# A change to a kernel

A Trainium2 kernel in raw Bass. Each change is traced through the code before it is run; then its result is given, and at the end why.

## The inputs

From the reference program:

~~~python
kernel_name = 'mk_adaln_attn_ffn_d1_seqx_r4_6756a5'
~~~

The reference program's inputs, by name, type and shape:

~~~text
x: float32 [64, 64, 512]
itok_B_0_7: int32 [64]
fside_8xS_0: float32 [8, 64]
itok_B_1_198: int32 [64]
L0_cond_weights: float32 [8, 64, 64]
L0_attn_Wq: float32 [512, 512]
L0_attn_Wk: float32 [512, 512]
L0_attn_Wv: float32 [512, 512]
L0_attn_Wo: float32 [512, 512]
L0_cond2_weights: float32 [200, 64, 64]
L0_ffn_w_up: float32 [1024, 512]
L0_ffn_w_down: float32 [512, 1024]
~~~

## The kernel

This version passes the check below. Parts that the changes do not touch are left out, as marked.

~~~python
from contextlib import ExitStack
import concourse.bass as bass
from concourse import mybir
ALU = mybir.AluOpType
ACT = mybir.ActivationFunctionType
AX = mybir.AxisListType
F32 = mybir.dt.float32
F32R = mybir.dt.float32r
BF16 = mybir.dt.bfloat16
I32 = mybir.dt.int32
RADD = bass.bass_isa.ReduceOp.add
P = 128
B, T, D = 64, 64, 512
H, DH = 16, 32
FF = 1024
NPAIR = B // 2
KC = D // P
FC = FF // P
HC = P // DH
GT = 2 * P
AHEAD = 4
MAGIC = 12582912.0
QB = 127.0
EPS = 1e-5
N_CST = H * T + P + P + HC
HALF = 2048
def adaln_attn_ffn(nc, x, idx1, bias_table, idx2, w1, wqT, wkT, wvT, woT, w2, upT, downT, cst, out):
    ctx = ExitStack()
    with ctx:
        def sb(name, shape, dt=F32):
            return ctx.enter_context(nc.sbuf_tensor(name, shape, dt))
        def sem(name):
            return ctx.enter_context(nc.semaphore(name))
# ... lines 34 to 36 left out
        up_w = sb("up_w", [P, KC, FF], BF16)
        down_w = sb("down_w", [P, FC, D], BF16)
        cst_sb = sb("cst_sb", [P, N_CST])
        alibi = cst_sb[:, 0:H * T].rearrange("p (h k) -> p h k", h=H)
        had = cst_sb[:, H * T:H * T + P]
# ... lines 42 to 44 left out
        ident_bf = sb("ident_bf", [P, P], BF16)
# ... lines 46 to 48 left out
        x_in = sb("x_in", [P, 2, D])
        w1_in = sb("w1_in", [P, 2, T])
        bias_in = sb("bias_in", [P, 2, P])
        x_res = sb("x_res", [P, 2, D])
        w2_in = sb("w2_in", [P, 2, T])
        h_sum = sb("h_sum", [P, 2, KC, P])
# ... lines 55 to 65 left out
        x1 = sb("x1", [P, 2, D])
        gT = sb("gT", [P, KC, P])
        gT2 = sb("gT2", [P, KC, P])
        y1 = sb("y1", [P, D])
        q1 = sb("q1", [P, D], BF16)
        q1T = sb("q1T", [P, KC, P], BF16)
        late = sb("late", [P, HALF])
        sq = late[:, 0:FF].rearrange("p (m t) -> p m t", m=FC)
        sq_hi = sb("sq_hi", [P, FC, P], F32R)
        sq_lo = sb("sq_lo", [P, FC, P], F32R)
        hid = sb("hid", [P, 2, FC, P])
        hid_odd = sb("hid_odd", [P, FC // 2, P])
        hid_max = sb("hid_max", [P, P])
        q2 = hid_odd[:].rearrange("p m t -> p (m t)").bitcast(BF16).rearrange("p (m t) -> p m t", m=FC)
        q2T = sb("q2T", [P, FC, P], BF16)
        out_sb = late[:, FF:HALF].rearrange("p (s n) -> p s n", s=2)
        sc1 = sb("sc1", [P, 2, 6])
        sc2 = sb("sc2", [P, 2, 6])
        wsum = sb("wsum", [P, 2, 6])
# ... lines 85 to 91 stand in the diff
        p_alibi = sem("p_alibi")
        s_alibi = sem("s_alibi")
# ... lines 94 to 99 left out
        s_wlo = sem("s_wlo")
# ... lines 101 to 106 left out
        s_fclip = sem("s_fclip")
        s_fready = sem("s_fready")
# ... lines 109 to 114 stand in the diff
        s_s = sem("s_s")
        s_pt = sem("s_pt")
        s_pv = sem("s_pv")
        s_wo = sem("s_wo")
        s_g = sem("s_g")
# ... lines 120 to 122 left out
        s_f2 = sem("s_f2")
        s_maxt = sem("s_maxt")
        s_scale = sem("s_scale")
        s_down = sem("s_down")
        a_hhi = sem("a_hhi")
        a_qk = sem("a_qk")
        a_v = sem("a_v")
        a_exp = sem("a_exp")
        a_pt = sem("a_pt")
        a_kbd = sem("a_kbd")
        a_ohi = sem("a_ohi")
        a_g = sem("a_g")
        a_y1 = sem("a_y1")
        a_relu = sem("a_relu")
        a_sq = sem("a_sq")
# ... lines 138 to 147 left out
        d_x1 = sem("d_x1")
# ... lines 149 to 157 left out
        d_fly = sem("d_fly")
# ... lines 159 to 162 left out
        d_scale2 = sem("d_scale2")
        d_back2 = sem("d_back2")
# ... lines 165 to 171 stand in the diff
        p_pn = sem("p_pn")
        p_g = sem("p_g")
        DOWN, WO, QK0, VAL, QK1, QK2, QK3 = range(7)
# ... lines 175 to 186 stand in the diff
            return ps[:, :].rearrange("p (e n) -> p e n", e=2)[:, :, 0:KC * T].rearrange("p e (m t) -> p e m t", m=KC)
# ... lines 188 to 193 stand in the diff
            return t.rearrange("p m (e t) -> p e m t", e=2)
        def ffn_stage(n, half):
            return (late[:, :], hid[:].rearrange("p a b c -> p (a b c)"))[half]
        def ffn_half(n, half):
            return (up_w, down_w)[n][:].rearrange("p a b -> p (a b)")[:, half * HALF:(half + 1) * HALF]
        def butterflies(eng, src, dst, st, done):
# ... lines 200 to 226 left out
        def _(sp):
# ... lines 228 to 248 left out
            sp.dma_start(flat(pT), cst[:, 0:H * T]).then_inc(s_alibi, 16)
            for c in range(2, 6):
                load_cond1(c, c - 1)
            sp.wait_ge(s_idx2, 16)
            for c in range(2):
                load_cond2(c)
            for half in range(2):
                sp.wait_ge(s_fclip, half + 1)
                load_ffn_weight(sp, 1, half)
# ... lines 258 to 271 stand in the diff
                for m in range(KC):
                    for e in range(2):
                        r = slice(e * T, e * T + T)
                        for f in range(2):
                            n = m * P + f * T
                            mm = pe.matmul(dst[f * T:f * T + T, e, m, :], tokens[r, n:n + T], w[r, :], start=True, stop=True)
                return mm
            def cond1(c):
                condition(h_out(c), x_in[:, c % 2, :], w1_in[:, c % 2, :]).then_inc(s_h, 1)
            def split_product(dst, lhs, rhs):
                parts = [(0, 0), (0, 1), (1, 0)]
                for k in range(KC):
                    for n, (a, b) in enumerate(parts):
                        mm = pe.matmul(dst, lhs(a, k), rhs(b, k), start=(k == 0 and n == 0),
                                       stop=(k == KC - 1 and n == 2))
                return mm
            def qk_job(group, job, dst):
                name, m = JOBS[job]
                w, h = (w_hi[name], w_lo[name]), (h_hi, h_lo)
                split_product(dst[:, 0:GT], lambda a, k: w[a][:, k, m * P:(m + 1) * P],
                              lambda b, k: h[b][:, group % 2, k, :]).then_inc(s_qk, 1)
            def keep_clock(n, bf, dst=bank[0]):
# ... lines 294 to 299 stand in the diff
                    for r in range(2):
                        rows = slice(r * T, r * T + T)
                        for e in range(2):
                            t0 = (c % 2) * P + e * T
                            dst = bank[r][e * T:e * T + T, :].rearrange("q (a h b k) -> q a b h k", a=2, h=2, b=2)
                            mm = pe.matmul(dst[:, m // 2, m % 2], qT[rows, (c // 2) % 2, m, t0:t0 + T],
                                           k_bd[rows, c % 2, m, :, e * T:e * T + T], start=True, stop=True)
                        if m == KC - 1:
                            mm.then_inc(s_s, 1)
            def qk(c, n):
# ... lines 310 to 318 left out
                if n == 2:
                    pe.wait_ge(a_v, c + 1)
                if n == 3:
                    pe.wait_ge(a_qk, jobs_done(c, 1))
                qk_job(1 + job // N_JOBS, job % N_JOBS, ring(c, (QK0, QK1, QK2, QK3)[n]))
# ... lines 324 to 330 stand in the diff
                split_product(ring(c, VAL), lambda a, k: h[a][:, (c // 2) % 2, k, t],
                              lambda b, k: w[b][:, k, :]).then_inc(s_v, 1)
            def w_total(n):
                pe.wait_ge(s_cst, 16)
                pe.wait_ge(s_fsum, 3 * n + 1)
                pe.matmul(ps_total, wsum[:, n, 5:6].broadcast_to([P, P]), had[:, 0:1], start=True, stop=True).then_inc(s_ftotal, 1)
            def turn_p(c, r):
# ... lines 338 to 340 left out
                for m in range(KC):
                    j = 8 * r + 2 * m
                    mm = pe.transpose(bank[r][:, m * P:(m + 1) * P],
                                      s[:, c % 2, j:j + 2, :].rearrange("p h k -> p (h k)"), ident)
                mm.then_inc(s_pt, 1)
            def pv(c):
# ... lines 347 to 349 left out
                for a in range(KC // 2):
                    for e in range(2):
                        n = a * P + e * T
                        for j in range(HC):
                            d = slice(j * DH, j * DH + DH)
                            for b in range(2):
                                rows = slice(b * T, b * T + T)
                                mm = pe.matmul(bank[6 + b][d, n:n + T], v_kd[rows, c % 4, e, a, d],
                                               pT[rows, j // 2, 2 * a + j % 2, e * T:e * T + T], start=True, stop=True)
                mm.then_inc(s_pv, 1)
            def o_product(c):
# ... lines 361 to 367 stand in the diff
                w, o = (w_hi["wo"], w_lo["wo"]), (oT_hi, oT_lo)
                split_product(ring(c + 1, WO), lambda a, k: o[a][:, k, :],
                              lambda b, k: w[b][:, k, :]).then_inc(s_wo, 1)
# ... lines 371 to 379 stand in the diff
                    mm = pe.matmul(bank[6][:, m * P:(m + 1) * P], gT[:, m, :], had, start=True, stop=True)
                mm.then_inc(s_f1, 1)
            def turn_q1(f):
                if f == 0:
# ... lines 384 to 390 stand in the diff
                    pe.wait_ge(d_q1t, f + 1)
                if f == 0:
# ... lines 393 to 399 stand in the diff
                if f == 0:
                    pe.wait_ge(d_hadr, 1)
                pe.wait_ge(d_sqlo, 2 * f + half + 1)
                for part in (sq_hi, sq_lo):
# ... lines 404 to 409 stand in the diff
            def spread_scale(f):
                pe.wait_ge(d_scale2, f + 1)
                pe.matmul(ps_scale, sc2[:, f % 2, 4:5].broadcast_to([P, P]), ident, start=True, stop=True).then_inc(s_scale, 1)
            def down(f):
# ... lines 414 to 430 stand in the diff
                pe.wait_ge(s_cin1[c % 2], 80 * (c // 2 + 1))
# ... lines 432 to 437 left out
            def first_job():
                for n, (w, h) in enumerate(((w_hi, h_hi), (w_lo, h_hi), (w_hi, h_lo))):
# ... lines 440 to 442 left out
                    for k in range(KC):
                        mm = pe.matmul(bank[2][:, 0:GT], w["wk"][:, k, 0:P], h[:, 0, k, :], start=(n == 0 and k == 0),
# ... lines 445 to 449 left out
            pe.wait_ge(s_wlo, 1)
            pe.wait_ge(a_hhi, 2)
            first_job()
            for job in range(1, 8):
                if job % KC == 0:
                    pe.wait_ge(s_wlo, job // KC + 1)
                if job >= 2:
                    pe.wait_ge(a_qk, job - 1)
# ... lines 458 to 478 stand in the diff
                    o_product(c - 1)
# ... lines 480 to 523 stand in the diff
                rows = src.rearrange("(k p) n -> p k n", p=P)
# ... lines 525 to 539 left out
            def copy_next_qk(c, n):
                job = 4 * c + n
                copy_qk(N_JOBS + job + 1, 1 + job // N_JOBS, job % N_JOBS, ring(c, (QK0, QK1, QK2, QK3)[n]))
# ... lines 543 to 555 left out
            def exp(c, half):
                hs = slice(8 * half, 8 * half + 8)
                act.wait_ge(d_less, 2 * c + half + 1)
                act.activation(s[:, c % 2, hs, :], s[:, c % 2, hs, :], ACT.Exp).then_inc(a_exp, 1)
            def copy_pt(c, r):
                act.wait_ge(s_pt, 2 * c + r + 1)
                act.activation(pT[:, r].rearrange("p a b -> p (a b)"), bank[r], ACT.Copy).then_inc(a_pt, 1)
            def copy_o(c):
                act.wait_ge(s_pv, c + 1)
                act.activation(by_bank(oT_hi[:]), pv_out, ACT.Copy).then_inc(a_ohi, 1)
            def copy_g(c):
                act.wait_ge(s_g, c + 1)
                act.activation(by_batch(gT[:]), cond_out(ps67), ACT.Copy).then_inc(a_g, 1)
            def scale_y1(f):
                act.wait_ge(d_scale1, f + 1)
                act.activation(y1[:, :], bank[6], ACT.Copy, bias=MAGIC, scale=sc1[:, f % 2, 3:4]).then_inc(a_y1, 1)
            def half_of(t, half):
# ... lines 573 to 579 stand in the diff
            def square_hi(f, half):
                act.wait_ge(a_sq, 2 * f + half + 1)
# ... lines 582 to 588 stand in the diff
                act.activation(ffn_half(n, half), ffn_stage(n, half), ACT.Abs, accum_out=wsum[:, n, half:half + 1]).then_inc(a_fsum, 1)
            def w_round(n, half):
                act.wait_ge(s_fsum, 3 * n + 3)
                st = ffn_stage(n, half)
                act.activation(st, st, ACT.Copy, bias=MAGIC, scale=wsum[:, n, 4:5]).then_inc(a_fround, 1)
# ... lines 594 to 613 left out
            act.wait_ge(s_wlo, 1)
            spread_k(0)
            for job in range(4, 8):
                copy_qk(job + 1, 0, job, bank[2 + job % 2])
                if job == 6:
                    copy_hi(2)
# ... lines 620 to 676 stand in the diff
            def hi_part(name):
# ... lines 678 to 680 left out
            def lo_part(name, hi_done, count):
# ... lines 682 to 684 left out
                ins.then_inc(s_wlo, 1)
# ... lines 686 to 709 left out
            def add_alibi(c, half):
                hs = slice(8 * half, 8 * half + 8)
                dve.wait_ge(s_s, 2 * c + half + 1)
                dve.scalar_tensor_tensor(s[:, c % 2, hs, :].rearrange("p h k -> p (h k)"), bank[half], DH ** -0.5,
                                         alibi[:, hs, :].rearrange("p h k -> p (h k)"), ALU.mult, ALU.add).then_inc(d_alibi, 1)
            def row_max(c, half):
                hs = slice(8 * half, 8 * half + 8)
                dve.wait_ge(d_alibi, 2 * c + half + 1)
                dve.tensor_reduce(srow[:, 0, hs], s[:, c % 2, hs, :], AX.X, ALU.max).then_inc(d_max, 1)
            def less_max(c, half):
                hs = slice(8 * half, 8 * half + 8)
                dve.wait_ge(d_max, 2 * c + half + 1)
                dve.tensor_tensor(s[:, c % 2, hs, :], s[:, c % 2, hs, :], srow[:, 0, hs].unsqueeze(2).broadcast_to([P, 8, T]),
                                  ALU.subtract).then_inc(d_less, 1)
            def exp_sum(c, half):
                hs = slice(8 * half, 8 * half + 8)
                dve.wait_ge(a_exp, 2 * c + half + 1)
                dve.tensor_reduce(srow[:, 1, hs], s[:, c % 2, hs, :], AX.X, ALU.add).then_inc(d_sum, 1)
            def exp_recip(c, half):
                hs = slice(8 * half, 8 * half + 8)
                dve.wait_ge(d_sum, 2 * c + half + 1)
                dve.reciprocal(srow[:, 2, hs], srow[:, 1, hs]).then_inc(d_recip, 1)
            def split_o(c):
                dve.wait_ge(a_ohi, c + 1)
                dve.tensor_tensor(by_bank(oT_lo[:]), pv_out, by_bank(oT_hi[:].bitcast(F32)), ALU.subtract).then_inc(d_olo, 1)
# ... lines 735 to 743 stand in the diff
            def limit1(f):
                dve.wait_ge(d_max1, f + 1)
                dve.tensor_scalar(sc1[:, f % 2, 1:2], sc1[:, f % 2, 0:1], D ** -0.5, EPS, ALU.mult, ALU.max).then_inc(d_lim1, 1)
            def invert1(f):
                dve.wait_ge(d_lim1, f + 1)
                dve.reciprocal(sc1[:, f % 2, 2:3], sc1[:, f % 2, 1:2]).then_inc(d_inv1, 1)
            def scale1(f):
                dve.wait_ge(d_inv1, f + 1)
                dve.tensor_scalar(sc1[:, f % 2, 3:4], sc1[:, f % 2, 2:3], QB, D ** -0.5, ALU.mult, ALU.mult).then_inc(d_scale1, 1)
            def back1(f):
                dve.tensor_scalar(sc1[:, f % 2, 4:5], sc1[:, f % 2, 1:2], wsum[:, 0, 3:4], 1.0 / QB, ALU.mult, ALU.mult).then_inc(d_back1, 1)
            def fold1(f):
                dve.wait_ge(d_back1, f + 1)
                dve.tensor_scalar(sc2[:, f % 2, 1:2], sc1[:, f % 2, 4:5], sc1[:, f % 2, 4:5], FF ** -0.5,
                                  ALU.mult, ALU.mult).then_inc(d_fold1, 1)
            def round1(f):
                dve.wait_ge(a_y1, f + 1)
# ... lines 761 to 767 stand in the diff
                ms = slice(4 * half, 4 * half + 4)
                dve.tensor_tensor(sq_lo[:, ms, :], sq[:, ms, :], sq_hi[:, ms, :].bitcast(F32),
                                  ALU.subtract).then_inc(d_sqlo, 1)
# ... lines 771 to 777 stand in the diff
            def fly1(f):
                dve.wait_ge(d_fly, 8 * f + 4)
                butterflies(dve, hid[:, 0], hid[:, 1], 1, d_fly)
            def fly2(f):
# ... lines 782 to 788 stand in the diff
                dve.wait_ge(s_maxt, f + 1)
                dve.tensor_reduce(sc2[:, f % 2, 0:1], ps_max, AX.X, ALU.max).then_inc(d_max2, 1)
            def limit2(f):
                dve.wait_ge(d_fold1, f + 1)
                dve.wait_ge(d_max2, f + 1)
                dve.tensor_scalar(sc2[:, f % 2, 2:3], sc2[:, f % 2, 0:1], sc2[:, f % 2, 1:2], EPS, ALU.mult, ALU.max).then_inc(d_lim2, 1)
            def invert2(f):
                dve.wait_ge(d_lim2, f + 1)
                dve.reciprocal(sc2[:, f % 2, 3:4], sc2[:, f % 2, 2:3]).then_inc(d_inv2, 1)
            def scale2(f):
                dve.wait_ge(d_inv2, f + 1)
                dve.tensor_scalar(sc2[:, f % 2, 4:5], sc2[:, f % 2, 3:4], sc2[:, f % 2, 1:2], QB, ALU.mult, ALU.mult).then_inc(d_scale2, 1)
            def back2(f):
                dve.tensor_scalar(sc2[:, f % 2, 5:6], sc2[:, f % 2, 2:3], wsum[:, 1, 3:4], 1.0 / QB, ALU.mult, ALU.mult).then_inc(d_back2, 1)
            def apply_scale2(f):
                dve.wait_ge(s_scale, f + 1)
                dve.tensor_tensor(hid[:, 1], hid[:, 0], ps_scale.unsqueeze(1).broadcast_to([P, FC, P]), ALU.mult).then_inc(d_scaled, 1)
            def round2(f):
                dve.wait_ge(d_scaled, f + 1)
                dve.tensor_scalar(q2, hid[:, 1], MAGIC, MAGIC, ALU.add, ALU.subtract).then_inc(d_round2, 1)
            def clip2(f):
                dve.wait_ge(d_round2, f + 1)
                dve.tensor_scalar(q2T[:], q2, QB, -QB, ALU.min, ALU.max).then_inc(d_q2t, 1)
            def add_out(f):
                sl = f % 2
                dve.wait_ge(s_down, f + 1)
# ... lines 815 to 821 stand in the diff
            add_bias(0)
            add_bias(1)
            dve.wait_ge(a_hhi, 2)
            dve.tensor_tensor(h_lo[:, 0, :, P:GT], h_sum[:, 1], h_hi[:, 0, :, P:GT].bitcast(F32), ALU.subtract).then_inc(d_hlo1, 1)
# ... lines 826 to 828 left out
            dve.tensor_copy(ident_bf[:, :], ident).then_inc(s_identb, 1)
            dve.tensor_copy(had_r[:, :], had).then_inc(d_hadr, 1)
            for c in range(2, 4):
                w_abs_sum(0, c - 2)
                dve.wait_ge(p_hlo, 2)
                if c == 3:
                    dve.wait_ge(d_hlo1, 1)
                add_bias(c)
# ... lines 837 to 856 stand in the diff
                    square_lo(c - 2, 0)
                if pair(c - 3):
# ... lines 859 to 878 stand in the diff
                    fly2(c - 2)
# ... lines 880 to 891 stand in the diff
                if c == 1:
                    w_total(1)
                    w_scale(1)
                if pair(c - 1):
                    max1(c - 1)
# ... lines 897 to 925 left out
                if c == 1:
                    clip_high(0)
# ... lines 928 to 933 stand in the diff
                pool.wait_ge(a_hhi, c + 1)
                dst = (slice(None), (c // 2) % 2, slice(None), slice((c % 2) * P, (c % 2) * P + P))
                pool.tensor_tensor(h_lo[dst], h_sum[:, c % 2], h_hi[dst].bitcast(F32), ALU.subtract).then_inc(p_hlo, count)
            def normalize(c, half):
                hs = slice(8 * half, 8 * half + 8)
                pool.wait_ge(d_recip, 2 * c + half + 1)
                pool.tensor_tensor(s[:, c % 2, hs, :], s[:, c % 2, hs, :], srow[:, 2, hs].unsqueeze(2).broadcast_to([P, 8, T]),
                                   ALU.mult).then_inc(p_pn, 1)
# ... lines 942 to 952 left out
            def turn_g(f):
                pool.wait_ge(a_g, f + 1)
# ... lines 955 to 968 stand in the diff
def _constants():
    import numpy as np
    slopes = 0.5 ** (np.arange(1, H + 1, dtype=np.float32) * np.float32(8.0 / H))
    q, k = np.arange(P)[:, None] % T, np.arange(T)[None, :]
    bias = np.where(k <= q, 1.0, 0.0)[:, None, :] * slopes[None, :, None] * (k - q)[:, None, :]
    bias = np.where((k <= q)[:, None, :], bias, -1e30).reshape(P, H * T)
    had = np.ones((1, 1))
    while had.shape[0] < P:
        had = np.block([[had, had], [had, -had]])
# ... lines 978 to 1001 left out
~~~

## The check

Each version is built for the chip and then run in the instruction-level simulator with its race detector on. The run must end, and the outputs must be finite and agree with the reference within bounds. A version can fail by a data race, a semaphore race, a deadlock, NaN or inf, wrong values, a read of memory that it has not written, or a refusal by the build. The simulator fills memory that was never written with NaN and refuses most reads of bytes that still belong to an earlier tile. The race detector takes semaphore waits and drains, with what follows from them, as order. Queue order serves between TensorE's matmuls and transposes, except in the row-tile case below; on another engine it does not order a compute instruction's write after an earlier compute instruction's read, whatever the distance. It also counts as data races, when nothing orders them, two engines on one PSUM bank and 32-partition quadrant, reads included; two matmuls from different row tiles of one tiling mode into one bank and quadrant; and two Pool instructions in which different Q7 cores both read or both write the same 16 partitions, the cores being counted from each operand's start partition. A wait on an engine's compute instruction covers its earlier compute instructions. Most reads of SBUF or PSUM bytes last written under another tensor's name are refused, padding included.

## Change 1, to the kernel above

~~~diff
--- before.py
+++ after.py
@@ -85,7 +85,6 @@
         ps01, ps23, ps45, ps67 = [ctx.enter_context(nc.psum_tensor(f"bank{i}{i + 1}", [P, 1024], F32)) for i in (0, 2, 4, 6)]
         bank = [ps[:, n * 512:n * 512 + 512] for ps in (ps01, ps23, ps45, ps67) for n in range(2)]
         ps_max, ps_scale, ps_total = bank[5][:, 0:P], bank[5][:, P:2 * P], bank[5][:, 2 * P:2 * P + 1]
-        ps_f2 = ps45[:, :].rearrange("p (m t) -> p m t", m=FC)
         s_idx1 = sem("s_idx1")
         s_idx2 = sem("s_idx2")
         s_cst = sem("s_cst")
@@ -109,6 +108,7 @@
         s_cin1 = [sem(f"s_cin1_{i}") for i in range(2)]
         s_cin2 = [sem(f"s_cin2_{i}") for i in range(2)]
         s_stored = [sem(f"s_stored_{i}") for i in range(2)]
+        p_neg = sem("p_neg")
         s_h = sem("s_h")
         s_qk = sem("s_qk")
         s_v = sem("s_v")
@@ -165,7 +165,6 @@
         d_scaled = sem("d_scaled")
         d_round2 = sem("d_round2")
         d_q2t = sem("d_q2t")
-        d_g = sem("d_g")
         d_out = sem("d_out")
         d_hlo1 = sem("d_hlo1")
         p_hlo = sem("p_hlo")
@@ -175,12 +174,12 @@
         N_STEP = NPAIR + 3
         N_JOBS = 2 * KC
         LAST_JOB = 4 * (NPAIR - 2)
+        LAST = NPAIR - 1
+        TAIL = NPAIR - 2
         def pair(p):
             return 0 <= p < NPAIR
         def jobs_done(c, n):
             return N_JOBS + min(4 * c + n + 1, LAST_JOB)
-        def next_group(c):
-            return 4 * c < LAST_JOB
         def ring(c, n):
             return bank[2 + (7 * c + n) % 2]
         def cond_out(ps):
@@ -188,6 +187,14 @@
         def h_out(c):
             return cond_out((ps67, ps45)[c % 2] if c < AHEAD else ps01)
         pv_out = ps67[:, :].rearrange("p (b n) -> p b n", b=2)[:, :, 0:2 * P].rearrange("p b (a t) -> p b a t", a=KC // 2)
+        def x1_of(c):
+            return (x1 if c < TAIL else x_res)[:, c % 2, :]
+        def ffn_banks(f):
+            return ps01 if f == LAST else ps45
+        def f2_out(f):
+            return ffn_banks(f)[:, :].rearrange("p (m t) -> p m t", m=FC)
+        def neg_w2(c):
+            return x_in[:, c % 2, 0:T]
         def by_bank(t):
             return t.rearrange("p (a b) t -> p b a t", b=2)
         def by_batch(t):
@@ -258,14 +265,19 @@
             for c in range(N_STEP):
                 if pair(c + 6):
                     load_cond1(c + 6, c + 5)
-                if pair(c - 3):
+                if c - 3 == LAST:
+                    for half in range(2):
+                        n = slice(half * (D // 2), (half + 1) * (D // 2))
+                        sp.wait_ge(d_out, NPAIR + half)
+                        sp.dma_start(out[bass.ds(LAST * P, P), n], out_sb[:, LAST % 2, n]).then_inc(s_stored[LAST % 2], 16)
+                elif pair(c - 3):
                     sp.wait_ge(d_out, c - 2)
                     sp.dma_start(out[bass.ds((c - 3) * P, P), :], out_sb[:, (c - 3) % 2, :]).then_inc(s_stored[(c - 3) % 2], 16)
                 if c >= 1 and pair(c + 1):
                     sp.wait_ge(s_g, c)
                     load_cond2(c + 1)
             sp.wait_ge(s_stored[0], 16 * (NPAIR // 2))
-            sp.wait_ge(s_stored[1], 16 * (NPAIR // 2))
+            sp.wait_ge(s_stored[1], 16 * (NPAIR // 2 + 1))
         @block.tensor
         def _(pe):
             def condition(dst, tokens, w):
@@ -294,6 +306,8 @@
                 for _ in range(n):
                     pe.matmul(dst, bf[:, 0:P], bf[:, 0:512], start=True, stop=True)
             def scores(c):
+                if c > 0:
+                    pe.wait_ge(a_pt, 2 * c)
                 pe.wait_ge(a_qk, N_JOBS + 8 * (c // 2))
                 pe.wait_ge(a_kbd, c + 1)
                 for m in range(KC):
@@ -324,7 +338,7 @@
             def v_product(c):
                 if c == 0:
                     pe.wait_ge(s_wlo, 3)
-                else:
+                elif c < LAST:
                     pe.wait_ge(d_x1, c)
                 w, h = (w_hi["wv"], w_lo["wv"]), (h_hi, h_lo)
                 t = slice((c % 2) * P, (c % 2) * P + P)
@@ -361,7 +375,7 @@
                 if c == 0:
                     pe.wait_ge(s_wlo, 4)
                 pe.wait_ge(d_olo, c + 1)
-                if next_group(c):
+                if c < TAIL:
                     pe.wait_ge(a_qk, jobs_done(c, 3))
                 else:
                     pe.wait_ge(d_out, c - 2)
@@ -371,9 +385,23 @@
             def cond2(c):
                 pe.wait_ge(d_x1, c + 1)
                 condition(cond_out(ps67), x1[:, c % 2, :], w2_in[:, c % 2, :]).then_inc(s_g, 1)
+            def cond2_turned(c):
+                pe.wait_ge(d_x1, c + 1)
+                pe.wait_ge(p_neg, c - TAIL + 2)
+                dst, w = cond_out(ps67), (w2_in[:, c % 2, :], neg_w2(c))
+                for n in range(KC):
+                    for e in range(2):
+                        r = slice(e * T, e * T + T)
+                        for f in range(2):
+                            for m in range(KC):
+                                sign = ((m & n) ^ ((m & n) >> 1)) & 1
+                                x0 = m * P + f * T
+                                mm = pe.matmul(dst[f * T:f * T + T, e, n, :], x1_of(c)[r, x0:x0 + T], w[sign][r, :],
+                                               start=(m == 0), stop=(m == KC - 1))
+                mm.then_inc(s_g, 1)
             def hadamard1(f):
-                if f == NPAIR - 1:
-                    pe.wait_ge(d_g, 4)
+                if f >= TAIL - 1:
+                    pe.wait_ge(a_g, f + 1)
                 else:
                     pe.wait_ge(p_g, 4 * f + 4)
                 for m in range(KC):
@@ -384,7 +412,7 @@
                     pe.wait_ge(s_identb, 1)
                 pe.wait_ge(d_q1, f + 1)
                 for m in range(KC):
-                    mm = pe.transpose(bank[4].bitcast(BF16)[:, m * P:(m + 1) * P], q1[:, m * P:(m + 1) * P], ident_bf[:, :])
+                    mm = pe.transpose(ffn_banks(f)[:, 0:512].bitcast(BF16)[:, m * P:(m + 1) * P], q1[:, m * P:(m + 1) * P], ident_bf[:, :])
                 mm.then_inc(s_q1t, 1)
             def up(f, half):
                 if half == 0:
@@ -393,7 +421,7 @@
                     pe.wait_ge(s_fready, 2)
                 for m in range(4 * half, 4 * half + 4):
                     for k in range(KC):
-                        mm = pe.matmul(ps45[:, m * P:(m + 1) * P], up_w[:, k, m * P:(m + 1) * P], q1T[:, k, :],
+                        mm = pe.matmul(ffn_banks(f)[:, m * P:(m + 1) * P], up_w[:, k, m * P:(m + 1) * P], q1T[:, k, :],
                                        start=(k == 0), stop=(k == KC - 1))
                 mm.then_inc(s_up, 1)
             def hadamard2(f, half):
@@ -404,6 +432,10 @@
                     mm = pe.matmul(bank[4 + half], had_r[:, :], part[:, 4 * half:4 * half + 4, :].rearrange("p a b -> p (a b)"),
                                    start=part is sq_hi, stop=part is sq_lo)
                 mm.then_inc(s_f2, 1)
+            def hadamard2_whole(half):
+                pe.wait_ge(a_sq, 2 * LAST + half + 1)
+                pe.matmul(bank[half], had, sq[:, 4 * half:4 * half + 4, :].rearrange("p a b -> p (a b)"),
+                          start=True, stop=True).then_inc(s_f2, 1)
             def turn_max(f):
                 pe.wait_ge(d_colmax, f + 1)
                 pe.transpose(ps_max, hid_max[:, :], ident).then_inc(s_maxt, 1)
@@ -414,17 +446,27 @@
                 if f == 0:
                     pe.wait_ge(s_fready, 4)
                 pe.wait_ge(d_q2t, f + 1)
-                if next_group(f + 2):
+                if f < TAIL - 3:
                     pe.wait_ge(a_qk, jobs_done(f + 2, 2))
-                elif pair(f + 2):
-                    pe.wait_ge(a_v, f + 3)
-                elif pair(f + 1):
+                elif f == TAIL - 3:
+                    pe.wait_ge(a_v, NPAIR)
+                elif f == TAIL - 2:
+                    pe.wait_ge(a_v, NPAIR - 1)
+                else:
                     pe.wait_ge(d_x1, f + 2)
-                else:
-                    pe.wait_ge(d_out, f - 1)
                 for k in range(FC):
                     mm = pe.matmul(ring(f + 3, DOWN), q2T[:, k, :], down_w[:, k, :], start=(k == 0), stop=(k == FC - 1))
                 mm.then_inc(s_down, 1)
+            def last_down():
+                pe.wait_ge(d_out, LAST)
+                for blocks in range(2):
+                    pe.wait_ge(d_q2t, NPAIR + blocks)
+                    for half in range(2):
+                        for k in range(4 * blocks, 4 * blocks + 4):
+                            mm = pe.matmul(bank[2 + half][:, 0:D // 2], q2T[:, k, :], down_w[:, k, half * (D // 2):(half + 1) * (D // 2)],
+                                           start=(k == 0), stop=(k == FC - 1))
+                        if blocks == 1:
+                            mm.then_inc(s_down, 1)
             pe.wait_ge(s_zero, 1)
             keep_clock(27, y1[:, :].bitcast(BF16))
             def first_cond1(c):
@@ -458,21 +500,16 @@
                 qk_job(0, job, bank[2 + job % 2])
                 if job >= 6:
                     first_cond1(job - 4)
-            for c in range(N_STEP):
-                if pair(c):
-                    scores(c)
+            for c in range(TAIL):
+                scores(c)
                 if c == 0:
                     w_total(0)
                     v_product(0)
                 if pair(c - 2):
                     up(c - 2, 0)
                     up(c - 2, 1)
-                if c == NPAIR + 2:
-                    keep_clock(10, up_w[:, 0, :])
                 if pair(c - 3):
                     down(c - 3)
-                if c == NPAIR + 1:
-                    keep_clock(6, up_w[:, 0, :])
                 if c == 1:
                     qk(1, 0)
                 if pair(c - 1):
@@ -480,44 +517,88 @@
                 if pair(c - 2):
                     hadamard2(c - 2, 0)
                     hadamard2(c - 2, 1)
-                if next_group(c) and c != 1:
+                if c != 1:
                     qk(c, 0)
                 if pair(c + AHEAD) and c > 0:
                     next_cond1(c)
                 if pair(c - 1):
                     cond2(c - 1)
-                if pair(c) and c > 0:
+                if c > 0:
                     v_product(c)
                 if c == 0:
                     next_cond1(c)
-                if next_group(c):
-                    qk(c, 1)
+                qk(c, 1)
                 if c == 1:
                     w_total(1)
-                if c == NPAIR:
-                    keep_clock(12, up_w[:, 0, :])
                 if pair(c - 1):
                     hadamard1(c - 1)
-                if c == NPAIR + 1:
-                    keep_clock(22, up_w[:, 0, :])
                 if pair(c - 2):
                     turn_max(c - 2)
-                if pair(c):
-                    turn_p(c, 0)
-                if next_group(c):
-                    qk(c, 2)
-                if pair(c):
-                    turn_p(c, 1)
-                if c >= NPAIR:
-                    keep_clock(5, up_w[:, 0, :])
+                turn_p(c, 0)
+                qk(c, 2)
+                turn_p(c, 1)
                 if pair(c - 2):
                     spread_scale(c - 2)
-                if next_group(c):
-                    qk(c, 3)
-                if pair(c):
-                    pv(c)
+                qk(c, 3)
+                pv(c)
                 if pair(c - 1):
                     turn_q1(c - 1)
+            scores(30)
+            up(28, 0)
+            up(28, 1)
+            o_product(29)
+            hadamard2(28, 0)
+            hadamard2(28, 1)
+            v_product(30)
+            turn_p(30, 0)
+            cond2_turned(29)
+            turn_p(30, 1)
+            turn_max(28)
+            hadamard1(29)
+            spread_scale(28)
+            scores(31)
+            v_product(31)
+            turn_q1(29)
+            pv(30)
+            up(29, 0)
+            up(29, 1)
+            down(27)
+            o_product(30)
+            hadamard2(29, 0)
+            hadamard2(29, 1)
+            cond2_turned(30)
+            down(28)
+            hadamard1(30)
+            turn_p(31, 0)
+            turn_max(29)
+            turn_p(31, 1)
+            spread_scale(29)
+            turn_q1(30)
+            pv(31)
+            up(30, 0)
+            up(30, 1)
+            o_product(31)
+            hadamard2(30, 0)
+            hadamard2(30, 1)
+            cond2_turned(31)
+            down(29)
+            hadamard1(31)
+            turn_max(30)
+            keep_clock(8, up_w[:, 0, :], bank[7])
+            turn_q1(31)
+            keep_clock(2, up_w[:, 0, :], bank[7])
+            up(31, 0)
+            spread_scale(30)
+            up(31, 1)
+            hadamard2_whole(0)
+            hadamard2_whole(1)
+            down(30)
+            keep_clock(14, up_w[:, 0, :], bank[7])
+            turn_max(31)
+            keep_clock(4, up_w[:, 0, :], bank[7])
+            spread_scale(31)
+            keep_clock(6, up_w[:, 0, :], bank[7])
+            last_down()
         @block.scalar
         def _(act):
             def load_w(name, src):
@@ -573,7 +654,7 @@
                 return t[:, 4 * half:4 * half + 4, :].rearrange("p a b -> p (a b)")
             def relu(f, half):
                 act.wait_ge(s_up, 2 * f + half + 1)
-                act.activation(half_of(sq, half), bank[4 + half], ACT.Relu).then_inc(a_relu, 1)
+                act.activation(half_of(sq, half), ffn_banks(f)[:, half * 512:half * 512 + 512], ACT.Relu).then_inc(a_relu, 1)
             def square(f, half):
                 act.wait_ge(a_relu, 2 * f + half + 1)
                 act.activation(half_of(sq, half), half_of(sq, half), ACT.Square).then_inc(a_sq, 1)
@@ -582,7 +663,9 @@
                 act.activation(half_of(sq_hi, half), half_of(sq, half), ACT.Copy).then_inc(a_sqhi, 1)
             def copy_odd(f, half):
                 act.wait_ge(s_f2, 2 * f + half + 1)
-                odd = ps_f2[:, 4 * half:4 * half + 4].rearrange("p (a two) t -> p a two t", two=2)[:, :, 1]
+                if f == LAST:
+                    act.wait_ge(d_q2t, LAST)
+                odd = f2_out(f)[:, 4 * half:4 * half + 4].rearrange("p (a two) t -> p a two t", two=2)[:, :, 1]
                 act.activation(hid_odd[:, 2 * half:2 * half + 2, :], odd, ACT.Copy).then_inc(a_odd, 1)
             def w_abs_sum(n, half):
                 act.wait_ge(s_fraw[half], 16 * (n + 1))
@@ -620,57 +703,82 @@
             copy_hi(3)
             w_round(0, 0)
             w_round(0, 1)
-            for c in range(N_STEP):
+            def squares(f):
+                relu(f, 0)
+                square(f, 0)
+                relu(f, 1)
+                square_hi(f, 0)
+                square(f, 1)
+                square_hi(f, 1)
+            for c in range(TAIL):
                 if c == 2:
                     act.wait_ge(s_fclip, 3)
                 if pair(c - 2):
-                    relu(c - 2, 0)
-                    square(c - 2, 0)
-                    relu(c - 2, 1)
-                    square_hi(c - 2, 0)
-                    square(c - 2, 1)
-                    square_hi(c - 2, 1)
+                    squares(c - 2)
                 if c == 1:
                     w_abs_sum(1, 0)
-                if pair(c):
-                    exp(c, 0)
+                exp(c, 0)
                 if pair(c - 2):
                     copy_odd(c - 2, 0)
                     copy_odd(c - 2, 1)
-                if next_group(c):
-                    copy_next_qk(c, 0)
-                if pair(c):
-                    exp(c, 1)
+                copy_next_qk(c, 0)
+                exp(c, 1)
                 if c == 1:
                     w_abs_sum(1, 1)
                 if pair(c - 1):
                     copy_g(c - 1)
-                if pair(c):
-                    if c == 0:
-                        act.wait_ge(s_wlo, 3)
-                    copy_v(c)
-                if next_group(c):
-                    copy_next_qk(c, 1)
+                if c == 0:
+                    act.wait_ge(s_wlo, 3)
+                copy_v(c)
+                copy_next_qk(c, 1)
                 if c == 1:
                     w_round(1, 0)
                 if pair(c + AHEAD):
                     copy_hi(c + AHEAD)
-                if pair(c + 1):
-                    spread_k(c + 1)
-                if pair(c):
-                    copy_pt(c, 0)
+                spread_k(c + 1)
+                copy_pt(c, 0)
                 if pair(c - 1):
                     scale_y1(c - 1)
-                if next_group(c):
-                    copy_next_qk(c, 2)
-                if pair(c):
-                    copy_pt(c, 1)
-                if next_group(c):
-                    copy_next_qk(c, 3)
-                if pair(c):
-                    copy_o(c)
+                copy_next_qk(c, 2)
+                copy_pt(c, 1)
+                copy_next_qk(c, 3)
+                copy_o(c)
                 if c == 1:
                     w_round(1, 1)
+            spread_k(31)
+            squares(28)
+            exp(30, 0)
+            exp(30, 1)
+            copy_odd(28, 0)
+            copy_odd(28, 1)
+            copy_v(30)
+            copy_pt(30, 0)
+            copy_g(29)
+            copy_pt(30, 1)
+            scale_y1(29)
+            exp(31, 0)
+            exp(31, 1)
+            copy_v(31)
+            copy_o(30)
+            squares(29)
+            copy_odd(29, 0)
+            copy_odd(29, 1)
+            copy_g(30)
+            copy_pt(31, 0)
+            scale_y1(30)
+            copy_pt(31, 1)
+            copy_o(31)
+            squares(30)
+            copy_odd(30, 0)
+            copy_odd(30, 1)
+            copy_g(31)
+            scale_y1(31)
+            relu(31, 0)
+            square(31, 0)
+            relu(31, 1)
+            square(31, 1)
+            copy_odd(31, 0)
+            copy_odd(31, 1)
         @block.vector
         def _(dve):
             dve.memset(y1[:, 0:2 * P], 0.0).then_inc(s_zero, 1)
@@ -735,9 +843,9 @@
             def add_x(c):
                 dve.wait_ge(s_wo, c + 1)
                 dve.wait_ge(s_cin2[c % 2], (c - c % 2) * 24 + 48)
-                if c >= 2:
+                if 2 <= c < TAIL:
                     dve.wait_ge(d_out, c - 1)
-                dve.tensor_tensor(x1[:, c % 2, :], ring(c + 1, WO), x_res[:, c % 2, :], ALU.add).then_inc(d_x1, 1)
+                dve.tensor_tensor(x1_of(c), ring(c + 1, WO), x_res[:, c % 2, :], ALU.add).then_inc(d_x1, 1)
             def max1(f):
                 dve.wait_ge(s_f1, f + 1)
                 dve.tensor_reduce(sc1[:, f % 2, 0:1], bank[6], AX.X, ALU.max, apply_absolute_value=True).then_inc(d_max1, 1)
@@ -761,7 +869,7 @@
                 dve.tensor_scalar(q1[:, :], y1[:, :], MAGIC, QB, ALU.subtract, ALU.min).then_inc(d_q1, 1)
             def copy_q1t(f):
                 dve.wait_ge(s_q1t, f + 1)
-                dve.tensor_scalar(q1T[:].rearrange("p a b -> p (a b)"), bank[4].bitcast(BF16)[:, 0:D], -QB, None,
+                dve.tensor_scalar(q1T[:].rearrange("p a b -> p (a b)"), ffn_banks(f)[:, 0:512].bitcast(BF16)[:, 0:D], -QB, None,
                                   ALU.max).then_inc(d_q1t, 1)
             def square_lo(f, half):
                 dve.wait_ge(a_sqhi, 2 * f + half + 1)
@@ -771,7 +879,7 @@
             def fly0(f, half):
                 dve.wait_ge(a_odd, 2 * f + half + 1)
                 ms = slice(4 * half, 4 * half + 4)
-                even = ps_f2[:, ms].rearrange("p (a two) t -> p a two t", two=2)[:, :, 0]
+                even = f2_out(f)[:, ms].rearrange("p (a two) t -> p a two t", two=2)[:, :, 0]
                 dst = hid[:, 0, ms].rearrange("p (a two) t -> p a two t", two=2)
                 for n, op in enumerate((ALU.add, ALU.subtract)):
                     dve.tensor_tensor(dst[:, :, n], even, hid_odd[:, 2 * half:2 * half + 2, :], op).then_inc(d_fly, 1)
@@ -782,7 +890,7 @@
                 dve.wait_ge(d_fly, 8 * f + 6)
                 butterflies(dve, hid[:, 1], hid[:, 0], 2, d_fly)
             def col_max(f):
-                dve.wait_ge(d_fly, 8 * f + 8)
+                dve.wait_ge(d_fly, 8 * f + (8 if f < LAST else 10))
                 dve.tensor_reduce(hid_max[:, :], hid[:, 0].rearrange("p m t -> p t m"), AX.X, ALU.max,
                                   apply_absolute_value=True).then_inc(d_colmax, 1)
             def max2(f):
@@ -815,7 +923,32 @@
                 dve.wait_ge(d_back2, f + 1)
                 if f >= 2:
                     dve.wait_ge(s_stored[sl], (f - sl) * 8)
-                dve.scalar_tensor_tensor(out_sb[:, sl, :], ring(f + 3, DOWN), sc2[:, sl, 5:6], x1[:, sl, :],
+                dve.scalar_tensor_tensor(out_sb[:, sl, :], ring(f + 3, DOWN), sc2[:, sl, 5:6], x1_of(f),
+                                         ALU.mult, ALU.add).then_inc(d_out, 1)
+            def last_fly1(half):
+                dve.wait_ge(d_fly, 8 * LAST + 4 * half + 2)
+                blocks = slice(4 * half, 4 * half + 4)
+                butterflies(dve, hid[:, 0, blocks], hid[:, 1, blocks], 1, d_fly)
+            def last_fly2():
+                dve.wait_ge(d_fly, 8 * LAST + 8)
+                butterflies(dve, hid[:, 1], hid[:, 0], 2, d_fly)
+            def last_quantised(half):
+                blocks = slice(4 * half, 4 * half + 4)
+                if half == 0:
+                    dve.wait_ge(s_scale, NPAIR)
+                dve.tensor_tensor(hid[:, 1, blocks], hid[:, 0, blocks], ps_scale.unsqueeze(1).broadcast_to([P, 4, P]),
+                                  ALU.mult).then_inc(d_scaled, 1)
+                dve.wait_ge(d_scaled, NPAIR + half)
+                dve.tensor_scalar(q2[:, blocks], hid[:, 1, blocks], MAGIC, MAGIC, ALU.add, ALU.subtract).then_inc(d_round2, 1)
+                dve.wait_ge(d_round2, NPAIR + half)
+                dve.tensor_scalar(q2T[:, blocks], q2[:, blocks], QB, -QB, ALU.min, ALU.max).then_inc(d_q2t, 1)
+            def last_out(half):
+                n = slice(half * (D // 2), (half + 1) * (D // 2))
+                dve.wait_ge(s_down, NPAIR + half)
+                dve.wait_ge(d_back2, NPAIR)
+                if half == 0:
+                    dve.wait_ge(s_stored[LAST % 2], 16 * (NPAIR // 2 - 1))
+                dve.scalar_tensor_tensor(out_sb[:, LAST % 2, n], bank[2 + half][:, 0:D // 2], sc2[:, LAST % 2, 5:6], x1_of(LAST)[:, n],
                                          ALU.mult, ALU.add).then_inc(d_out, 1)
             hi_part("wk")
             lo_part("wk", d_whi, 1)
@@ -837,20 +970,19 @@
             w_total(0)
             dve.wait_ge(p_alibi, 4)
             w_scale(0)
-            for c in range(N_STEP):
+            for c in range(TAIL):
                 if pair(c - 2):
                     copy_q1t(c - 2)
                 if pair(c - 3):
                     clip2(c - 3)
                 if pair(c - 1):
                     split_o(c - 1)
-                if pair(c):
-                    add_alibi(c, 0)
-                    add_alibi(c, 1)
-                    row_max(c, 0)
-                    row_max(c, 1)
-                    less_max(c, 0)
-                    less_max(c, 1)
+                add_alibi(c, 0)
+                add_alibi(c, 1)
+                row_max(c, 0)
+                row_max(c, 1)
+                less_max(c, 0)
+                less_max(c, 1)
                 if c == 2:
                     clip_low(1, 1)
                 if pair(c - 2):
@@ -859,20 +991,13 @@
                     add_out(c - 3)
                 if pair(c - 2):
                     square_lo(c - 2, 1)
-                if pair(c):
-                    exp_sum(c, 0)
+                exp_sum(c, 0)
                 if pair(c - 1):
                     add_x(c - 1)
                 if pair(c - 2):
                     fly0(c - 2, 0)
                     fly0(c - 2, 1)
-                if pair(c):
-                    exp_recip(c, 0)
-                if c == NPAIR:
-                    dve.wait_ge(a_g, c)
-                    butterflies(dve, gT[:], gT2[:], 0, d_g)
-                    dve.wait_ge(d_g, 2)
-                    butterflies(dve, gT2[:], gT[:], 1, d_g)
+                exp_recip(c, 0)
                 if pair(c - 2):
                     fly1(c - 2)
                     fold1(c - 2)
@@ -880,12 +1005,10 @@
                 if pair(c + AHEAD) and c > 0:
                     dve.wait_ge(p_hlo, c + 3)
                     add_bias(c + AHEAD)
-                if pair(c):
-                    exp_sum(c, 1)
+                exp_sum(c, 1)
                 if pair(c - 2):
                     col_max(c - 2)
-                if pair(c):
-                    exp_recip(c, 1)
+                exp_recip(c, 1)
                 if c == 0:
                     dve.wait_ge(p_hlo, c + 3)
                     add_bias(c + AHEAD)
@@ -928,6 +1051,123 @@
                     clip_low(1, 0)
                 if c == 2:
                     clip_high(1)
+            copy_q1t(28)
+            clip2(27)
+            split_o(29)
+            add_alibi(30, 0)
+            add_alibi(30, 1)
+            row_max(30, 0)
+            row_max(30, 1)
+            less_max(30, 0)
+            less_max(30, 1)
+            square_lo(28, 0)
+            square_lo(28, 1)
+            add_x(29)
+            exp_sum(30, 0)
+            exp_sum(30, 1)
+            exp_recip(30, 0)
+            exp_recip(30, 1)
+            fly0(28, 0)
+            fly0(28, 1)
+            fly1(28)
+            fold1(28)
+            fly2(28)
+            col_max(28)
+            max2(28)
+            limit2(28)
+            invert2(28)
+            scale2(28)
+            max1(29)
+            limit1(29)
+            back2(28)
+            invert1(29)
+            scale1(29)
+            back1(29)
+            apply_scale2(28)
+            add_alibi(31, 0)
+            add_alibi(31, 1)
+            round1(29)
+            row_max(31, 0)
+            row_max(31, 1)
+            copy_q1t(29)
+            less_max(31, 0)
+            less_max(31, 1)
+            split_o(30)
+            round2(28)
+            add_out(27)
+            clip2(28)
+            exp_sum(31, 0)
+            exp_sum(31, 1)
+            exp_recip(31, 0)
+            exp_recip(31, 1)
+            square_lo(29, 0)
+            square_lo(29, 1)
+            add_x(30)
+            fly0(29, 0)
+            fly0(29, 1)
+            fly1(29)
+            fold1(29)
+            fly2(29)
+            col_max(29)
+            max1(30)
+            max2(29)
+            limit1(30)
+            limit2(29)
+            invert1(30)
+            invert2(29)
+            scale1(30)
+            scale2(29)
+            back2(29)
+            back1(30)
+            apply_scale2(29)
+            round1(30)
+            round2(29)
+            copy_q1t(30)
+            split_o(31)
+            add_out(28)
+            clip2(29)
+            square_lo(30, 0)
+            square_lo(30, 1)
+            add_x(31)
+            fly0(30, 0)
+            fly0(30, 1)
+            fly1(30)
+            fold1(30)
+            fly2(30)
+            col_max(30)
+            max1(31)
+            limit1(31)
+            invert1(31)
+            scale1(31)
+            back1(31)
+            add_out(29)
+            round1(31)
+            max2(30)
+            limit2(30)
+            copy_q1t(31)
+            invert2(30)
+            scale2(30)
+            back2(30)
+            fold1(31)
+            apply_scale2(30)
+            round2(30)
+            clip2(30)
+            fly0(31, 0)
+            last_fly1(0)
+            fly0(31, 1)
+            last_fly1(1)
+            last_fly2()
+            col_max(31)
+            add_out(30)
+            max2(31)
+            limit2(31)
+            invert2(31)
+            scale2(31)
+            back2(31)
+            last_quantised(0)
+            last_quantised(1)
+            last_out(0)
+            last_out(1)
         @block.gpsimd
         def _(pool):
             def split_lo(c, count=1):
@@ -955,14 +1195,25 @@
                 butterflies(pool, gT[:], gT2[:], 0, p_g)
                 pool.wait_ge(p_g, 4 * f + 2)
                 butterflies(pool, gT2[:], gT[:], 1, p_g)
-            for c in range(N_STEP):
-                if 0 <= c - 1 < NPAIR - 1:
+            def negate_w2(c):
+                pool.wait_ge(s_cin2[c % 2], (c - c % 2) * 24 + 48)
+                pool.wait_ge(s_g, c - 1)
+                pool.wait_ge(s_h, NPAIR)
+                pool.tensor_scalar(neg_w2(c), w2_in[:, c % 2, :], -1.0, None, ALU.mult).then_inc(p_neg, 1)
+            for c in range(TAIL):
+                if pair(c - 1):
                     turn_g(c - 1)
-                if pair(c):
-                    normalize(c, 0)
-                    normalize(c, 1)
+                normalize(c, 0)
+                normalize(c, 1)
                 if pair(c + AHEAD):
                     split_lo(c + AHEAD)
+            negate_w2(29)
+            normalize(30, 0)
+            normalize(30, 1)
+            negate_w2(30)
+            normalize(31, 0)
+            normalize(31, 1)
+            negate_w2(31)
 _ORDER = ["x", "itok_B_0_7", "fside_8xS_0", "itok_B_1_198", "L0_cond_weights", "L0_attn_Wq", "L0_attn_Wk",
           "L0_attn_Wv", "L0_attn_Wo", "L0_cond2_weights", "L0_ffn_w_up", "L0_ffn_w_down"]
 _TRANSPOSED = {"L0_attn_Wq", "L0_attn_Wk", "L0_attn_Wv", "L0_attn_Wo", "L0_ffn_w_up", "L0_ffn_w_down"}
~~~

### Trace

1. The diff, in order.
- Names: `ps_f2` and `d_g` go; `p_neg`, `LAST = 31`, `TAIL = 30`, `x1_of`, `ffn_banks`, `f2_out` and `neg_w2` (in `x_in`) come.
- SP: the last store is cut into two halves on `d_out` 32 and 33; `s_stored[1]` ends at 16 * 17.
- PE: `scores` waits on `a_pt`; `v_product` and `down` change their ring waits (banks 2, 3).
- PE: `cond2_turned` (banks 6, 7), `hadamard2_whole` (banks 0, 1) and `last_down` (banks 2, 3) are new; the loop stops at c = 29 and a hand-written tail follows.
- ACT: `relu` and `copy_odd` follow `ffn_banks`; the tail is written out.
- DVE: `add_x` gets `if 2 <= c < TAIL`; `last_fly1`, `last_fly2`, `last_quantised` and `last_out` are new; the tail is written out.
- Pool: `negate_w2` is new; the tail is written out.

2. Ring banks in the PE tail. Could a write land on a product not yet read?
- `o_product(29)`: ring(30,1), 211, bank 3, after `a_qk` 128.
- `v_product(30)`: 213, bank 3, after `d_x1` 30.
- `v_product(31)`: 220, bank 2, with no wait of its own; its last user qk(29,2) was copied by `a_qk` 127, inside the 128 already awaited.
- `down(27)`: 210, bank 2, after `a_v` 32.
- `o_product(30)`: 218, bank 2, after `d_out` 28.
- `down(28)`: bank 3, after `a_v` 31.
- `o_product(31)`: bank 3, after `d_out` 29.
- `down(29)`: bank 2, after `d_x1` 31. `down(30)`: bank 3, after `d_x1` 32.
- `last_down`: after `d_out` 31.
Every bank has its reader's wait.

3. `cond2_turned`. `e` chooses both the row tile and the bank (6 or 7), so two row tiles never share a bank. `start=(m == 0)` opens one group per `n, e, f` and it closes before the next; the Trainium skill's page on PSUM says a first matmul clears bits of bank and quadrant, not data, so finished groups stay. The sign is the parity of `m & n`, the 4-point Hadamard that `butterflies` on `gT` gave. `neg_w2` writes `x_in` after `s_h` 32, when every cond1 has read it; for 31 it also waits `s_g` 30, so the read of slot 1 by 29 is over. `p_neg` 1, 2, 3 match `c - TAIL + 2`. Sound.

4. Last pair. `d_fly` starts at 248: fly0 gives 250, `last_fly1(0)` waits 250 and gives 252, fly0 gives 254, `last_fly1(1)` waits 254 and gives 256, `last_fly2` waits 256 and gives 258, and `col_max` waits 8 * 31 + 10 = 258. `last_quantised` raises `d_q2t` to 32 and 33, as `last_down` awaits; `s_down` goes 32, 33, as `last_out` awaits. `copy_odd(31, ·)` overwrites `q2` bytes only after `d_q2t` 31. The inside of `butterflies` is left out; it already takes 4 blocks for `gT`.

5. Banks 0 and 1. `scores(31)` waits `a_pt` 62, so both copies of pair 30 are out. `hadamard2_whole` waits `a_sq` 63 and 64, after `relu` has read. The `keep_clock` calls write bank 7 after `hadamard1(31)` has waited `a_g` 32. No collision appears.

6. `x1` slots. `x1_of(c)` is `x1` for c < 30, so pair 29 uses `x1[:, 1]`, the slot that pair 27 held. `add_out(27)` reads `x1_of(27)`, the same `x1[:, 1]`. Does `add_x(29)` stay behind `add_out(27)`? Its code is `if 2 <= c < TAIL: dve.wait_ge(d_out, c - 1)`; with 29 < 30 it waits for `d_out` >= 28.

7. Who raises `d_out` to 28? One increment comes from each `add_out(f)`. The loop is now `for c in range(TAIL)`, c = 0..29, with `add_out(c - 3)`:
- first: c = 3, `add_out(0)`, `d_out` 1, then `add_x(2)` waits 1;
- middle: c = 15, `add_out(12)`, `d_out` 13, then `add_x(14)` waits 13;
- last: c = 29, `add_out(26)`, `d_out` 27, then `add_x(28)` waits 27.
In the loop each wait is met exactly. After it `d_out` stands at 27.

8. The DVE tail reads `copy_q1t(28)`, `clip2(27)`, `split_o(29)`, the score steps of 30, `square_lo(28, 0)`, `square_lo(28, 1)`, `add_x(29)`, and only much later `round2(28)`, `add_out(27)`. All stand on the vector queue. The Trainium skill's page on PSUM calls the VectorE queue strict FIFO, so `add_out(27)` cannot pass the waiting `add_x(29)`. `last_out` is later still, and no other engine increments `d_out`. The value stays 27 and the wait for 28 never ends.

9. Is the wait reached? `split_o(29)` needs `a_ohi` 30, from `copy_o(29)` in the ACT loop. `add_alibi(30, ·)` needs `scores(30)`, which has `a_pt` 60 and `a_kbd` 31. `square_lo(28, ·)` needs `squares(28)`, fed by `up(28, ·)` after `copy_q1t(28)`. `s_wo` 30 comes from `o_product(29)`, and `s_cin2[1]` 720 from the load after `s_g` 28. Nothing earlier blocks, so DVE arrives and stops. PE then halts at `v_product(30)` on `d_x1` 30, ACT at `copy_v(30)`, SP at `d_out` 28.

10. Weighing. The ring banks, the turned conditioning and the split last pair hold on the printed lines. The stop at `add_x(29)` is certain on every schedule, since it compares two instructions of one in-order queue. The slot hazard on `x1[:, 1]` is never reached because that same wait blocks it. The forecast is a hang near the start of the tail.

Verdict before the run: it deadlocks (chance of passing: 3 in 100).

### Result

The version deadlocked.

~~~text
DeadlockException: Deadlock detected!
simulate(): machine quiescent with 63 timeline(s) still parked — deadlock:
  core 0 I-11838: parked on SemWait { wait: SyncWait { sync_type: semaphore, id: 133, ant_name: Some("s_v"), wait_mode: sem_ge_imm, wait_value: Some(31), wait_reg: None }, receive_overhead_ns: 8 }
  core 0 I-14357: parked on SemWait { wait: SyncWait { sync_type: semaphore, id: 187, ant_name: Some("d_out"), wait_mode: sem_ge_imm, wait_value: Some(28), wait_reg: None }, receive_overhead_ns: 7 }
[cut]
~~~

## Trying a fix

Steps 6 to 8 found this: `d_out` 28 is the wait of `add_x(29)`, also SP's for pair 27; `s_v` 31 is ACT's stalled `copy_v(30)`. Pair 29 needs storage apart from `x1[:, 1]`; `gT2` is free after `turn_g(28)`, whereas `x_res[:, 1]` is reloaded for 31.

~~~diff
--- before.py
+++ after.py
@@ -189,4 +189,6 @@
         pv_out = ps67[:, :].rearrange("p (b n) -> p b n", b=2)[:, :, 0:2 * P].rearrange("p b (a t) -> p b a t", a=KC // 2)
         def x1_of(c):
+            if c == TAIL - 1:
+                return gT2[:].rearrange("p a b -> p (a b)")
             return (x1 if c < TAIL else x_res)[:, c % 2, :]
         def ffn_banks(f):
@@ -844,5 +846,5 @@
                 dve.wait_ge(s_wo, c + 1)
                 dve.wait_ge(s_cin2[c % 2], (c - c % 2) * 24 + 48)
-                if 2 <= c < TAIL:
+                if 2 <= c < TAIL - 1:
                     dve.wait_ge(d_out, c - 1)
                 dve.tensor_tensor(x1_of(c), ring(c + 1, WO), x_res[:, c % 2, :], ALU.add).then_inc(d_x1, 1)
~~~

`add_x(29)` now writes `gT2`, so it needs no `d_out` 28 and the tail order stays. Pool's last use of `gT2` is ordered before it through `p_g` 116, `hadamard1(28)`, `s_f1` 29 and `max1(28)`. Both readers, `cond2_turned(29)` and `add_out(29)`, go through `x1_of`, and nothing rewrites `gT2` later. No space is added. The risk is a second fault further down the tail, whose printed waits otherwise recount consistently. Chance of passing: 85 in 100.

The patched version passed the check.

The run confirms that the tail finishes with `gT2` as pair 29's residual buffer; no chip was tried. The patch cures the fault: the self-blocking wait goes, its hazard goes with it, and the reordered tail stays. It costs only `gT2`'s room until `add_out(29)`. Four statements lean on left-out lines: that `copy_v(30)` is the `s_v` waiter, that the reload for 31 fills `x_res[:, 1]`, that 116 closes Pool's use, and that nothing rewrites `gT2` later.

## Why change 1 failed

The rule is code order on one engine together with the statement of the Trainium skill's page on PSUM that the VectorE queue is strict FIFO: a wait cannot be met by an increment placed behind it in the same queue. Before the change, iteration c = 30 ran `add_out(27)` ahead of `add_x(29)`, so the wait for `d_out` 28 could be met, and that wait protected the slot. A chip would hang too (not run).

The trace in hindsight. The forecast was right. Step 8 decided it, on the count in step 7, and step 6 named the slot that the wait guarded. Recounted, these hold: the ring sums 210, 211, 213, 218 and 220, `a_qk` 127 and 128, `s_cin2[1]` 720, and `d_fly` 248 to 258. Step 4 rested partly on the left-out body of `butterflies`. The failing run stopped before `cond2_turned(29)` and `scores(31)`; the patched version ran through them and the last pair and passed, which agrees with steps 3 to 5.

To carry over. When an engine's instructions are reordered, as when a loop's last trips are unrolled, recount each wait on a semaphore that only that engine raises: the needed increment must come earlier in that engine's queue, and a moved buffer write must still follow the old value's last read.
